# A change to a kernel

A Trainium2 kernel in Tile for eight cores. Each change is traced through the code before it is run; then its result is given, and at the end why.

## The inputs

From the reference program:

~~~python
kernel_name = 'mk_adj_ffn_d1_adj_r2_ac410e'
~~~

The reference program's inputs, by name, type and shape, before any split over the cores:

~~~text
x: bfloat16 [1354, 512]
adj: bfloat16 [1354, 1354]
L0_gnn_weight: bfloat16 [512, 512]
L0_gnn_bias: bfloat16 [512]
L0_ffn_norm_w: bfloat16 [512]
L0_ffn_w_macro: bfloat16 [4, 512]
L0_ffn_w_micro: bfloat16 [4, 2, 512]
L0_ffn_w1: bfloat16 [8, 1024, 512]
L0_ffn_w2: bfloat16 [8, 512, 1024]
~~~

## The kernel

This version passes the check below.

~~~python
import concourse.bass as bass
from concourse import mybir
BF = mybir.dt.bfloat16
F32 = mybir.dt.float32
ACT = mybir.ActivationFunctionType
OP = mybir.AluOpType
AX = mybir.AxisListType
ET = mybir.EngineType
G8 = [list(range(8))]
N, D, E, F = 1354, 512, 8, 1024
T, C = 85, 64
TP = 86
JT = [128] * 10 + [74]
EULER = 2.718281828459045
DA = 256
def input_shard_spec():
    return {}
def kernel(tc, ins, outs):
    nc = tc.nc
    PSUM = bass.MemoryType.PSUM
    with (
        tc.tile_pool(name="sb", bufs=1) as sb,
        tc.tile_pool(name="mm", bufs=4, space=PSUM) as pmm,
        tc.tile_pool(name="mp", bufs=2, space=PSUM) as pmp,
        tc.tile_pool(name="zt", bufs=2, space=PSUM) as pzt,
        tc.manual_schedule(engines={ET.PE, ET.DVE, ET.Activation, ET.Pool, ET.SP}),
    ):
        body(nc, tc, ins, outs, sb, pmm, pmp, pzt)
def body(nc, tc, ins, outs, sb, pmm, pmp, pzt):
    x, adj = ins["x"], ins["adj"]
    wg, bg = ins["L0_gnn_weight"], ins["L0_gnn_bias"]
    nw, wma, wmi = ins["L0_ffn_norm_w"], ins["L0_ffn_w_macro"], ins["L0_ffn_w_micro"]
    w1, w2 = ins["L0_ffn_w1"], ins["L0_ffn_w2"]
    out = outs[0]
    pe, dve, act, pool = nc.tensor, nc.vector, nc.scalar, nc.gpsimd
    def mm():
        return pmm.tile([128, 512], F32, name="mm", tag="mm")
    def tpt():
        return pmm.tile([128, 1024], BF, name="tpt", tag="mm")
    def mpt():
        return pmp.tile([128, 512], F32, name="mp", tag="mp")
    def ztt():
        return pzt.tile([128, 512], F32, name="zt", tag="zt")
    def mat(o, lhsT, rhs, start, stop):
        pe.matmul(o, lhsT=lhsT, rhs=rhs, start=start, stop=stop, skip_group_check=True)
    pact = act.partition_id()
    xa = sb.tile([128, 11, D], BF, name="xa")
    adjr = sb.tile([T, 2, N], BF, name="adjr")
    xo = sb.tile([T, 2, D], BF, name="xo")
    wgs = sb.tile([128, 4, D], BF, name="wgs")
    r13 = sb.tile([13, D], BF, name="r13")
    bgs = sb.tile([1, D], BF, name="bgs")
    w1n = sb.tile([128, 8, D], BF, name="w1n")
    w2n = sb.tile([128, 4, F], BF, name="w2n")
    def load_x(eng, a, b):
        eng.dma_start(out=xa[:, a:b, :], in_=x[a * 128 : b * 128, :].rearrange("(t p) d -> p t d", p=128))
    load_x(nc.sync, 0, 2)
    load_x(nc.sync, 2, 4)
    pw = nc.sync.snap(nc.sync.partition_id())
    load_x(nc.sync, 8, 10)
    nc.sync.dma_start(out=xa[:74, 10, :], in_=x[1280:1354, :])
    nc.sync.dma_start(out=wgs[:], in_=wg[:, :].rearrange("(k p) d -> p k d", p=128))
    nc.sync.dma_start(out=w1n[:], in_=w1[bass.ds(pw, 1), :, :].rearrange("o (t p) d -> p (o t) d", p=128))
    nc.sync.dma_start(out=w2n[:], in_=w2[bass.ds(pw, 1), :, :].rearrange("o (t p) f -> p (o t) f", p=128))
    rs_a = act.snap((pact * 1184) // 7)
    act.dma_start(out=adjr[:], in_=adj[bass.ds(rs_a, 170), :].rearrange("(p h) j -> p h j", h=2))
    load_x(act, 4, 6)
    load_x(act, 6, 8)
    act.dma_start(out=xo[:], in_=x[bass.ds(rs_a, 170), :].rearrange("(p h) d -> p h d", h=2))
    zero = sb.tile([128, D], BF, name="zero")
    dve.memset(zero[:], 0.0)
    ident = sb.tile([128, 128], BF, name="ident")
    pool.memset(ident[:], 0.0)
    pool.affine_select(out=ident[:], in_=ident[:], compare_op=OP.not_equal, fill=1.0, base=0,
                       pattern=[[-1, 128]], channel_multiplier=1)
    eps5 = sb.tile([128, 1], F32, name="eps5")
    pool.memset(eps5[:], 1e-5)
    pool.dma_start(out=r13[0:4, :], in_=wma[:, :])
    pool.dma_start(out=r13[4:12, :], in_=wmi[:, :, :].rearrange("g e d -> (g e) d"))
    pool.dma_start(out=r13[12:13, :], in_=nw[:].unsqueeze(0))
    pool.dma_start(out=bgs[:], in_=bg[:].unsqueeze(0))
    eps6 = sb.tile([128, 1], F32, name="eps6")
    pool.memset(eps6[:], 1e-6)
    ones = sb.tile([128, 170], BF, name="ones")
    pool.memset(ones[:], 1.0)
    omean = sb.tile([128, 128], BF, name="omean")
    pool.memset(omean[:], -1.0 / D)
    tri = sb.tile([T, T], BF, name="tri")
    pool.affine_select(out=tri[:], in_=ones[:T, :T], compare_op=OP.is_ge, fill=0.0, base=0,
                       pattern=[[1, T]], channel_multiplier=-1)
    iot = sb.tile([T, C], BF, name="iot")
    pool.iota(iot[:], pattern=[[1, C]], base=1, channel_multiplier=0, allow_small_or_imprecise_dtypes=True)
    tie = sb.tile([T, 4, 4], F32, name="tie")
    pool.memset(tie[:], 0.0)
    pool.affine_select(out=tie[:], in_=tie[:], compare_op=OP.is_gt, fill=1e-37, base=0,
                       pattern=[[1, 4], [-1, 4]], channel_multiplier=0)
    eul = sb.tile([T, 2, 8], F32, name="eul")
    pool.memset(eul[:], EULER)
    wx = [sb.tile([128, 4, 25], BF, name=f"wx{L}") for L in range(2)]
    pool.memset(wx[0][:, :, 12:13], -1.0 / D)
    pool.memset(wx[1][:, :, 12:13], 0.0)
    warm = sb.tile([128, 1], F32, name="warm")
    act.activation(warm[:], eps5[:], ACT.Sqrt)
    def pe_warm(n):
        w = ztt()
        for i in range(n):
            mat(w[:], zero[:, 0:128], zero[:], True, True)
    st = sb.tile([128, 11, 6], F32, name="st")
    mv = sb.tile([128, 11, 2], F32, name="mv")
    acc = sb.tile([128, 11, 2], F32, name="acc")
    junk = sb.tile([128, D], BF, name="junk")
    rst = sb.tile([128, 11], F32, name="rst")
    adjT = sb.tile([128, 11, 2, T], BF, name="adjT")
    adjS = sb.tile([128, 11, 2 * T], BF, name="adjS")
    def stats(j):
        P = JT[j]
        dve.bn_stats(st[:P, j, :], xa[:P, j, :])
        dve.bn_aggr(mv[:P, j, :], st[:P, j, :])
    def stats_act(j):
        P = JT[j]
        act.activation(junk[:P, :], xa[:P, j, :], ACT.Identity, accum_out=acc[:P, j, 0:1])
        act.activation(junk[:P, :], xa[:P, j, :], ACT.Square, accum_out=acc[:P, j, 1:2])
        pool.tensor_tensor(mv[:P, j, 0:1], acc[:P, j, 0:1], acc[:P, j, 0:1], OP.mult)
        pool.tensor_scalar(mv[:P, j, 0:1], mv[:P, j, 0:1], 1.0 / (D * D), None, OP.mult)
        pool.tensor_scalar(mv[:P, j, 1:2], acc[:P, j, 1:2], 1.0 / D, None, OP.mult)
        pool.tensor_tensor(mv[:P, j, 1:2], mv[:P, j, 1:2], mv[:P, j, 0:1], OP.subtract)
    def sqrt(j0, j1):
        P = JT[j0]
        act.activation(rst[:P, j0:j1], mv[:P, j0:j1, 1], ACT.Sqrt, bias=eps5[:P, :])
    def recip(j0, j1):
        P = JT[j0]
        dve.reciprocal(rst[:P, j0:j1], rst[:P, j0:j1])
    def scale(eng, *js):
        for j in js:
            P = JT[j]
            eng.tensor_scalar(adjS[:P, j, :], adjT[:P, j].rearrange("p h t -> p (h t)"), rst[:P, j : j + 1], None, OP.mult)
    def adj_tr(a, b):
        t = tpt()
        P = JT[a]
        for j in range(a, b):
            for h in range(2):
                o = ((j - a) * 2 + h) * TP
                pe.transpose(t[:P, o : o + T], adjr[:, h, j * 128 : j * 128 + P], ident[:T, :T])
        act.copy(adjT[:P, a:b].rearrange("p j h t -> p (j h) t"),
                 t[:P, 0 : (b - a) * 2 * TP].rearrange("p (j t) -> p j t", t=TP)[:, :, 0:T])
    ax = [mm(), mm()]
    def ax_mm(*js):
        for j in js:
            P = JT[j]
            for k in range(4):
                mat(ax[k // 2][:, (k % 2) * 170 : (k % 2) * 170 + 170], xa[:P, j, k * 128 : (k + 1) * 128],
                    adjS[:P, j], j == 0 and k % 2 == 0, j == 10)
    pe_warm(10)
    stats(0)
    stats(1)
    stats(2)
    stats_act(3)
    sqrt(0, 3)
    recip(0, 3)
    adj_tr(0, 4)
    sqrt(3, 4)
    scale(pool, 0, 1, 2)
    stats(4)
    recip(3, 4)
    scale(pool, 3)
    adj_tr(4, 8)
    stats(5)
    sqrt(4, 6)
    adj_tr(8, 10)
    adj_tr(10, 11)
    ax_mm(0, 1, 2, 3)
    stats(8)
    recip(4, 6)
    scale(pool, 4, 5)
    sqrt(8, 9)
    stats_act(9)
    stats(6)
    recip(8, 9)
    scale(pool, 8)
    ax_mm(4, 5, 8)
    wrT = sb.tile([128, 4, 13], F32, name="wrT")
    t = tpt()
    for k in range(4):
        pe.transpose(t[:, k * 14 : k * 14 + 13], r13[:, k * 128 : (k + 1) * 128], ident[:13, :13])
    wrf = sb.tile([128, 4, 12], F32, name="wrf")
    stats(7)
    sqrt(9, 10)
    sqrt(6, 8)
    dve.tensor_copy(wrT[:], t[:, 0:56].rearrange("p (k c) -> p k c", c=14)[:, :, 0:13])
    recip(9, 10)
    scale(pool, 9)
    stats(10)
    sqrt(10, 11)
    recip(6, 8)
    scale(dve, 6, 7)
    xtp = [ztt(), ztt()]
    for db in range(4):
        o = (db % 2) * 170
        mat(xtp[db // 2][:, o : o + 170], bgs[0:1, db * 128 : (db + 1) * 128], ones[0:1, 0:170], db % 2 == 0, False)
        for h in range(2):
            mat(xtp[db // 2][:, o + h * T : o + h * T + T], xo[:, h, db * 128 : (db + 1) * 128], ident[:T, :T], False, False)
    ax_mm(9, 6, 7)
    recip(10, 11)
    scale(dve, 10)
    ax_mm(10)
    pool.tensor_tensor(wrf[:], wrT[:, :, 0:12], wrT[:, :, 12:13].to_broadcast([128, 4, 12]), OP.mult)
    pool.tensor_copy(wx[1][:, :, 0:12], wrf[:])
    pool.tensor_tensor(wx[1][:, :, 13:25], wrf[:], wx[1][:, :, 0:12], OP.subtract)
    wcm = mm()
    for k in range(4):
        mat(wcm[0:1, :], omean[:, 0:1], wgs[:, k, :], k == 0, k == 3)
    wm = mm()
    for k in range(4):
        mat(wm[:, 0:25], omean[:], wx[1][:, k, :], k == 0, k == 3)
    axT = sb.tile([128, 4, 2 * T], BF, name="axT")
    act.copy(axT[:, 0:2, :].rearrange("p k t -> p (k t)"), ax[0][:, 0:340])
    dve.tensor_copy(axT[:, 2:4, :].rearrange("p k t -> p (k t)"), ax[1][:, 0:340])
    wcs = sb.tile([1, D], BF, name="wcs")
    act.copy(wcs[:], wcm[0:1, :])
    cm = mm()
    for k in range(4):
        mat(cm[0:1, 0:170], ones[:, 0:1], axT[:, k, :], k == 0, k == 3)
    wms = sb.tile([128, 25], F32, name="wms")
    wc = sb.tile([128, 4, 12], F32, name="wc")
    dve.tensor_copy(wms[:], wm[:, 0:25])
    cs = sb.tile([1, 2 * T], BF, name="cs")
    dve.tensor_copy(cs[:], cm[0:1, 0:170])
    pool.tensor_tensor(wms[:, 0:12], wms[:, 0:12], wms[:, 13:25], OP.add)
    pool.tensor_tensor(wc[:], wrf[:], wms[:, 0:12].unsqueeze(1).to_broadcast([128, 4, 12]), OP.add)
    pool.tensor_copy(wx[0][:, :, 0:12], wc[:])
    pool.tensor_tensor(wx[0][:, :, 13:25], wc[:], wx[0][:, :, 0:12], OP.subtract)
    for db in range(4):
        o = (db % 2) * 170
        for k in range(4):
            mat(xtp[db // 2][:, o : o + 170], wgs[:, k, db * 128 : (db + 1) * 128], axT[:, k, :], False, False)
        if db % 2:
            for d2 in (db - 1, db):
                o = (d2 % 2) * 170
                mat(xtp[db // 2][:, o : o + 170], wcs[0:1, d2 * 128 : (d2 + 1) * 128], cs[:], False, True)
    w1T = sb.tile([128, 4, F], BF, name="w1T")
    w2T = sb.tile([128, 8, D], BF, name="w2T")
    def w_tr(i, t):
        if i < 4:
            for f in range(8):
                pe.transpose(t[:, f * 128 : (f + 1) * 128], w1n[:, f, i * 128 : (i + 1) * 128], ident[:])
        else:
            f0 = 2 * (i - 4)
            for f in range(2):
                for k in range(4):
                    pe.transpose(t[:, f * 512 + k * 128 : f * 512 + (k + 1) * 128],
                                 w2n[:, k, (f0 + f) * 128 : (f0 + f + 1) * 128], ident[:])
    def w_out(i, t, eng):
        f0 = 2 * (i - 4)
        dst = w1T[:, i, :] if i < 4 else w2T[:, f0 : f0 + 2, :].rearrange("p f d -> p (f d)")
        if eng is act:
            act.copy(dst, t[:])
        else:
            eng.tensor_copy(dst, t[:])
    sel_st = [dict(), dict()]
    def evac_zT(L, zt):
        s = sel_st[L]
        s["zT"] = sb.tile([128, 4, 2 * T], BF, name=f"zT{L}")
        return s["zT"]
    def logits(L, lg, ks, first, last):
        zT = sel_st[L]["zT"]
        for h in range(2):
            for k in ks:
                mat(lg[:T, h * 32 : h * 32 + 25], zT[:, k, h * T : (h + 1) * T], wx[L][:, k, :],
                    first and h == 0 and k == ks[0], last and k == ks[-1])
    def select(L, lg, between, after):
        s = sel_st[L]
        ls = sb.tile([T, 2, 12], F32, name=f"ls{L}")
        df = sb.tile([T, 2, 4, 4], F32, name=f"df{L}")
        rank = sb.tile([T, 2, 4], F32, name=f"rank{L}")
        sel = sb.tile([T, 2, 4, 2], F32, name=f"sel{L}")
        mask = sb.tile([T, 2, 4, 2], BF, name=f"mask{L}")
        lgv = lg[:T, 0:64].rearrange("p (h c) -> p h c", h=2)
        lo = s["lo"] = sb.tile([T, 2, 13], F32, name=f"lo{L}")
        dve.tensor_copy(lo[:], lgv[:, :, 12:25])
        dve.tensor_tensor(ls[:], lgv[:, :, 0:12], lo[:, :, 1:13], OP.add)
        l = ls[:, :, 0:4]
        m = ls[:, :, 4:12].rearrange("p h (g e) -> p h g e", e=2)
        dve.tensor_tensor(df[:], l.unsqueeze(2).to_broadcast([T, 2, 4, 4]), l.unsqueeze(3).to_broadcast([T, 2, 4, 4]), OP.subtract)
        dve.tensor_tensor(sel[:, :, :, 0], m[:, :, :, 0], m[:, :, :, 1], OP.is_ge)
        dve.tensor_tensor(df[:], df[:], tie[:].unsqueeze(1).to_broadcast([T, 2, 4, 4]), OP.is_ge)
        dve.tensor_tensor(sel[:, :, :, 1], m[:, :, :, 0], m[:, :, :, 1], OP.is_lt)
        dve.tensor_reduce(rank[:], df[:], AX.X, OP.add)
        dve.scalar_tensor_tensor(mask[:], rank[:].unsqueeze(3).to_broadcast([T, 2, 4, 2]), 2.0, sel[:], OP.is_lt, OP.mult)
        mk = mask[:].rearrange("p h g e -> p h (g e)")
        between()
        cum = mm()
        mat(cum[:T, 0:8], tri[:], mk[:, 0, :], True, True)
        mat(cum[:T, 8:16], tri[:], mk[:, 1, :], True, False)
        mat(cum[:T, 8:16], ones[:T, :T], mk[:, 0, :], False, True)
        pos = sb.tile([T, 2, 8], BF, name=f"pos{L}")
        S = sb.tile([T, 2, 4, 8, 16], BF, name=f"S{L}")
        after()
        dve.tensor_tensor(pos[:], cum[:T, 0:16].rearrange("p (h e) -> p h e", h=2), mk, OP.mult)
        s.update(ls=ls, l=l, m=m, rank=rank, sel=sel, pos=pos, S=S)
    def onehot(L, h, eng=dve, s0=0, s1=4):
        s = sel_st[L]
        sh = [T, s1 - s0, 8, 16]
        eng.tensor_tensor(s["S"][:, h, s0:s1], s["pos"][:, h, :].unsqueeze(1).unsqueeze(3).to_broadcast(sh),
                          iot[:].rearrange("p (s c) -> p s c", c=16)[:, s0:s1].unsqueeze(2).to_broadcast(sh), OP.is_equal)
    def dispatch(L, zn, during):
        s = sel_st[L]
        S = s["S"]
        cp = [mm() for k in range(4)]
        comp = [sb.tile([128, 8, 2, 4, 16], BF, name=f"comp{L}{i}") for i in range(2)]
        recv = [sb.tile([128, 8, 2, C], BF, name=f"recv{L}{i}") for i in range(2)]
        with tc.collective(replica_groups=G8, shared_outs=[recv[0][:], recv[1][:]], sems=2) as cc:
            for k in range(4):
                mat(cp[k][:], zn[0][:, k * 128 : (k + 1) * 128], S[:, 0].rearrange("p s e c -> p (s e c)"), True, False)
            for k in range(4):
                mat(cp[k][:], zn[1][:, k * 128 : (k + 1) * 128], S[:, 1].rearrange("p s e c -> p (s e c)"), False, True)
            n = [0, 0]
            for i in range(2):
                for kk in range(2):
                    k = 2 * i + kk
                    src = cp[k][:].rearrange("p (s e c) -> p e s c", s=4, e=8)
                    nws = wrT[:, k, 12:13]
                    if kk:
                        dve.tensor_scalar(comp[i][:, :, kk], src, nws, None, OP.mult)
                    else:
                        act.activation(comp[i][:, :, kk], src, ACT.Identity, scale=nws)
                n[i] = cc.remote_dma_broadcast_einops(recv[i][:].rearrange("p r k c -> p r (k c)"),
                                                      comp[i][:].rearrange("p e k s c -> p e (k s c)"),
                                                      remote_sem=cc.sems[i], rearrange="R p S f -> S p R f")
            for i in range(2):
                cc.wait_inc(cc.sems[i], n[i], acquire=[recv[i][:]])
            during()
        return recv
    def weights(L, r):
        s = sel_st[L]
        l, m, rank, sel, S = s["l"], s["m"], s["rank"], s["sel"], s["S"]
        mx = sb.tile([T, 2], F32, name=f"mx{L}")
        ex = sb.tile([T, 2, 4], F32, name=f"ex{L}")
        sm = sb.tile([T, 2], F32, name=f"sm{L}")
        um = sb.tile([T, 2, 4], F32, name=f"um{L}")
        ue = sb.tile([T, 2, 4, 2], F32, name=f"ue{L}")
        cw = sb.tile([T, 2, 8], F32, name=f"cw{L}")
        ud = sb.tile([T, 2, 4], F32, name=f"ud{L}")
        rb = lambda n: r.unsqueeze(2).to_broadcast([T, 2, n])
        dve.tensor_reduce(mx[:], l, AX.X, OP.max)
        dve.tensor_reduce(um[:], m, AX.X, OP.max)
        dve.tensor_tensor(ex[:], l, mx[:].unsqueeze(2).to_broadcast([T, 2, 4]), OP.subtract)
        dve.tensor_tensor(ue[:], m, um[:].unsqueeze(3).to_broadcast([T, 2, 4, 2]), OP.subtract)
        dve.tensor_tensor(ex[:], ex[:], rb(4), OP.mult)
        dve.tensor_tensor(ue[:], ue[:], r.unsqueeze(2).unsqueeze(3).to_broadcast([T, 2, 4, 2]), OP.mult)
        pool.tensor_tensor(ex[:], eul[:, :, 0:4], ex[:], OP.pow)
        pool.tensor_tensor(ue[:].rearrange("p h g e -> p h (g e)"), eul[:], ue[:].rearrange("p h g e -> p h (g e)"), OP.pow)
        dve.tensor_reduce(sm[:], ex[:], AX.X, OP.add)
        dve.reciprocal(sm[:], sm[:])
        dve.tensor_tensor(ex[:], ex[:], sm[:].unsqueeze(2).to_broadcast([T, 2, 4]), OP.mult)
        dve.scalar_tensor_tensor(ex[:], rank[:], 2.0, ex[:], OP.is_lt, OP.mult)
        dve.tensor_reduce(sm[:], ex[:], AX.X, OP.add)
        dve.tensor_scalar(sm[:], sm[:], 1e-9, None, OP.add)
        dve.reciprocal(sm[:], sm[:])
        dve.tensor_tensor(ex[:], ex[:], sm[:].unsqueeze(2).to_broadcast([T, 2, 4]), OP.mult)
        dve.tensor_reduce(um[:], ue[:], AX.X, OP.add)
        dve.reciprocal(um[:], um[:])
        dve.tensor_scalar(ud[:], um[:], 1e-9, None, OP.add)
        dve.reciprocal(ud[:], ud[:])
        dve.tensor_tensor(um[:], um[:], ud[:], OP.mult)
        dve.tensor_tensor(ex[:], ex[:], um[:], OP.mult)
        dve.tensor_tensor(cw[:].rearrange("p h (g e) -> p h g e", e=2), ex[:].unsqueeze(3).to_broadcast([T, 2, 4, 2]), sel[:], OP.mult)
        Sw = sb.tile([T, 2, 4, 8, 16], BF, name=f"Sw{L}")
        for h in range(2):
            dve.tensor_tensor(Sw[:, h], S[:, h], cw[:, h, :].unsqueeze(1).unsqueeze(3).to_broadcast([T, 4, 8, 16]), OP.mult)
        s["Sw"] = Sw
    def make_P(L):
        s = sel_st[L]
        Pm = sb.tile([128, 4, 2, T], BF, name=f"Pm{L}")
        t = tpt()
        for ss in range(4):
            for h in range(2):
                o = (ss * 2 + h) * TP
                pe.transpose(t[:, o : o + T], s["Sw"][:, h, ss].rearrange("p e c -> p (e c)"), ident[:T, :T])
        dve.tensor_copy(Pm[:].rearrange("p s h t -> p (s h) t"), t[:, 0 : 8 * TP].rearrange("p (j t) -> p j t", t=TP)[:, :, 0:T])
        s["Pm"] = Pm
    def mlp_h(L, recv, mid):
        hT = sb.tile([128, 8, 4, 8, 16], BF, name=f"hT{L}")
        NB = 4
        def half(f, i, hp):
            for kk in range(2):
                k = 2 * i + kk
                mat(hp[:], w1T[:, k, f * 128 : (f + 1) * 128], recv[i][:, :, kk, :], k == 0, k == 3)
        def evac(f, hp):
            act.activation(hT[:, f].rearrange("p s r c -> p r s c"), hp[:].rearrange("p (r s c) -> p r s c", r=8, s=4), ACT.Silu)
        hps = [mm() for f in range(NB)]
        for f in range(NB):
            half(f, 0, hps[f])
        for f in range(NB):
            half(f, 1, hps[f])
            evac(f, hps[f])
        for f in range(NB, 8):
            hp = mm()
            half(f, 0, hp)
            half(f, 1, hp)
            evac(f, hp)
            if f == 6:
                mid()
        return hT
    def mlp_y(L, hT):
        yr = [sb.tile([128, 4, w], BF, name=f"yr{L}{i}") for i, w in enumerate((DA, D - DA))]
        ys = [sb.tile([128, 4, w], BF, name=f"ys{L}{i}") for i, w in enumerate((DA, D - DA))]
        with tc.collective(replica_groups=G8, shared_outs=[yr[0][:], yr[1][:]], sems=2) as cc:
            n = [0, 0]
            for i, (c0, c1) in enumerate(((0, DA), (DA, D))):
                for s in range(4):
                    yp = mm()
                    for f in range(8):
                        mat(yp[:, 0 : c1 - c0], hT[:, f, s].rearrange("p r c -> p (r c)"), w2T[:, f, c0:c1], f == 0, f == 7)
                    if s % 2:
                        dve.tensor_copy(ys[i][:, s, :], yp[:, 0 : c1 - c0])
                    else:
                        act.copy(ys[i][:, s, :], yp[:, 0 : c1 - c0])
                n[i] = cc.remote_dma_broadcast_einops(yr[i][:], ys[i][:], remote_sem=cc.sems[i], rearrange="R (S c) s d -> S (R c) s d")
            for i in range(2):
                cc.wait_inc(cc.sems[i], n[i], acquire=[yr[i][:]])
        return yr
    zT = evac_zT(0, xtp)
    act.copy(zT[:, 0:2, :].rearrange("p k t -> p (k t)"), xtp[0][:, 0:340])
    act.copy(zT[:, 2, :], xtp[1][:, 0:170])
    dve.tensor_copy(zT[:, 3, :], xtp[1][:, 170:340])
    x1p = pmp.tile([128, 1024], BF, name="x1p", tag="mp")
    lg = mm()
    for k in (0, 1, 2, 3):
        if k == 3:
            logits(0, lg, range(4), True, True)
        for h in range(2):
            pe.transpose(x1p[:T, h * D + k * 128 : h * D + (k + 1) * 128], zT[:, k, h * T : (h + 1) * T], ident[:])
    wt = [tpt(), pzt.tile([128, 1024], BF, name="wt1", tag="zt"), pzt.tile([128, 1024], BF, name="wt2", tag="zt"),
          pmp.tile([128, 1024], BF, name="wt3", tag="mp")]
    x1s = sb.tile([T, 2, D], BF, name="x1s")
    ss = sb.tile([T, 2], F32, name="ss0")
    m2 = sb.tile([T, 2], F32, name="m20")
    rq = sb.tile([T, 2, 2], F32, name="rq")
    nmr = sb.tile([T, 2, 2], F32, name="nmr")
    for h in range(2):
        act.activation(junk[:T, :], x1p[:T, h * D : (h + 1) * D], ACT.Square, accum_out=ss[:, h : h + 1])
    act.copy(x1s[:].rearrange("p h d -> p (h d)"), x1p[:T, :])
    def between0():
        w_tr(0, wt[0])
        w_out(0, wt[0], act)
    def after0():
        nm = sel_st[0]["lo"][:, :, 0]
        dve.tensor_tensor(m2[:], nm, nm, OP.mult)
        dve.scalar_tensor_tensor(ss[:], ss[:], 1.0 / D, m2[:], OP.mult, OP.subtract)
        dve.tensor_scalar(rq[:, 0, :], ss[:], 1e-5, None, OP.add)
        dve.scalar_tensor_tensor(rq[:, 1, :], rq[:, 0, :], 1e-6, ss[:], OP.mult, OP.add)
        act.activation(rq[:], rq[:], ACT.Sqrt)
        for i in range(1, 4):
            w_tr(i, wt[i])
    select(0, lg, between0, after0)
    dve.reciprocal(rq[:], rq[:])
    dve.tensor_tensor(nmr[:], rq[:], sel_st[0]["lo"][:, :, 0].unsqueeze(1).to_broadcast([T, 2, 2]), OP.mult)
    onehot(0, 0)
    onehot(0, 1)
    rs1, rr = rq[:, 0, :], rq[:, 1, :]
    zn = [sb.tile([T, D], BF, name=f"zn0{h}") for h in range(2)]
    act.activation(zn[0][:], x1s[:, 0, :], ACT.Identity, bias=nmr[:, 1, 0:1], scale=rr[:, 0:1])
    dve.tensor_scalar(zn[1][:], x1s[:, 1, :], rr[:, 1:2], nmr[:, 1, 1:2], OP.mult, OP.add)
    w_out(1, wt[1], act)
    w_out(2, wt[2], dve)
    w_out(3, wt[3], dve)
    zh = sb.tile([T, 2, D], BF, name="zh")
    mp, ztp = [], []
    def during0():
        for i in range(4, 8):
            t = pzt.tile([128, 1024], BF, name=f"wt{i}", tag="zt")
            w_tr(i, t)
            w_out(i, t, dve if i % 2 == 0 else act)
        act.activation(zh[:, 0, :], x1s[:, 0, :], ACT.Identity, bias=nmr[:, 0, 0:1], scale=rs1[:, 0:1])
        dve.tensor_scalar(zh[:, 1, :], x1s[:, 1, :], rs1[:, 1:2], nmr[:, 0, 1:2], OP.mult, OP.add)
        mp.extend([mpt(), mpt()])
        ztp.extend([ztt(), ztt()])
        for h in range(2):
            mat(mp[h][:T, :], ident[:T, :T], zh[:, h, :], True, False)
        for db in range(4):
            for h in range(2):
                o = (db % 2) * 170 + h * T
                mat(ztp[db // 2][:, o : o + T], zh[:, h, db * 128 : (db + 1) * 128], ident[:T, :T], db % 2 == 0 and h == 0, False)
    recv = dispatch(0, zn, during0)
    weights(0, rr)
    hT = mlp_h(0, recv, lambda: make_P(0))
    act.activation(warm[:], eps5[:], ACT.Sqrt)
    yr = mlp_y(0, hT)
    Pm = sel_st[0]["Pm"]
    zT = evac_zT(1, ztp)
    ss1 = sb.tile([T, 2, 2], F32, name="ss1")
    lg = mm()
    r1 = sb.tile([T, 2], F32, name="r1")
    def mixT(i):
        for db in (0, 1) if i == 0 else (2, 3):
            o = (db % 2) * 170
            for s in range(4):
                mat(ztp[db // 2][:, o : o + 170], yr[i][:, s, (db % 2) * 128 : (db % 2 + 1) * 128],
                    Pm[:, s].rearrange("p h t -> p (h t)"), False, s == 3)
    def mix(i, h):
        c0, c1 = ((0, DA), (DA, D))[i]
        for s in range(4):
            mat(mp[h][:T, c0:c1], Pm[:, s, h, :], yr[i][:, s, :], False, s == 3)
        act.activation(junk[:T, c0:c1], mp[h][:T, c0:c1], ACT.Square, accum_out=ss1[:, h, i : i + 1])
    mixT(0)
    act.copy(zT[:, 0:2, :].rearrange("p k t -> p (k t)"), ztp[0][:, 0:340])
    mix(0, 0)
    mix(0, 1)
    logits(1, lg, range(0, 2), True, False)
    mixT(1)
    act.copy(zT[:, 2, :], ztp[1][:, 0:170])
    dve.tensor_copy(zT[:, 3, :], ztp[1][:, 170:340])
    mix(1, 0)
    logits(1, lg, range(2, 4), False, True)
    mix(1, 1)
    zn = [sb.tile([T, D], BF, name=f"zn1{h}") for h in range(2)]
    def between1():
        pe_warm(4)
        dve.tensor_reduce(r1[:], ss1[:], AX.X, OP.add)
        act.activation(r1[:], r1[:], ACT.Sqrt, scale=1.0 / D, bias=eps6[:T, :])
    def after1():
        dve.reciprocal(r1[:], r1[:])
        for h in range(2):
            act.activation(zn[h][:], mp[h][:T, :], ACT.Identity, scale=r1[:, h : h + 1])
    select(1, lg, between1, after1)
    onehot(1, 0)
    onehot(1, 1)
    pe_warm(5)
    xz = sb.tile([T, 2, D], F32, name="xz")
    def during1():
        act.activation(warm[:], eps5[:], ACT.Silu)
        pe_warm(8)
        for h in range(2):
            dve.tensor_tensor(xz[:, h, :], mp[h][:T, :], x1s[:, h, :], OP.add)
    recv = dispatch(1, zn, during1)
    weights(1, r1[:])
    hT = mlp_h(1, recv, lambda: make_P(1))
    yr = mlp_y(1, hT)
    Pm = sel_st[1]["Pm"]
    dst = out[0:1183, :].rearrange("(b t) d -> b t d", b=7)
    for i, (c0, c1) in enumerate(((0, DA), (DA, D))):
        w = c1 - c0
        ob = sb.tile([T, 2, w], BF, name=f"ob{i}")
        og = sb.tile([T, 8, 2, w], BF, name=f"og{i}")
        with tc.collective(replica_groups=G8, shared_outs=[og[:]], sems=1) as cc:
            for h in range(2):
                mo = mpt()
                for s in range(4):
                    mat(mo[:T, 0:w], Pm[:, s, h, :], yr[i][:, s, :], s == 0, s == 3)
                dve.tensor_tensor(ob[:, h, :], mo[:T, 0:w], xz[:, h, c0:c1], OP.add)
            n = cc.remote_dma_broadcast_einops(og[:], ob[:], remote_sem=cc.sems[0], repeat="R p h d -> S p R h d")
            cc.wait_inc(cc.sems[0], n, acquire=[og[:]])
        for h in range(2):
            (nc.sync if h == 0 else act).dma_start(out=dst[:, 0:168, c0:c1].rearrange("b (p h) d -> h p b d", h=2)[h], in_=og[0:84, 0:7, h, :])
        nc.sync.dma_start(out=out[1184:1354, c0:c1].rearrange("(p h) d -> p h d", h=2), in_=og[:, 7])
        act.dma_start(out=dst[:, 168:169, c0:c1].rearrange("b t d -> t b d"), in_=og[84:85, 0:7, 0, :])
        nc.sync.dma_start(out=out[1183:1184, c0:c1], in_=og[84:85, 6, 1, :])
~~~

## The check

Each version is built for the chip and then run in the instruction-level simulator with its race detector on. The run must end, and the outputs must be finite and agree with the reference within bounds. A version can fail by a data race, a semaphore race, a deadlock, NaN or inf, wrong values, a read of memory that it has not written, or a refusal by the build. The simulator fills memory that was never written with NaN and refuses most reads of bytes that still belong to an earlier tile. Tile gives a tile its slot at its first write; tiles of one tag take their slots in the order in which the code first writes them, while other ready work may be reordered; a deadlock over slots is found when the kernel is built.

## Change 1, to the kernel above

~~~diff
--- before.py
+++ after.py
@@ -58,15 +58,16 @@
     load_x(nc.sync, 2, 4)
     pw = nc.sync.snap(nc.sync.partition_id())
     load_x(nc.sync, 8, 10)
+    load_x(nc.sync, 6, 8)
     nc.sync.dma_start(out=xa[:74, 10, :], in_=x[1280:1354, :])
+    rs_s = nc.sync.snap((pw * 1184) // 7)
+    nc.sync.dma_start(out=xo[:], in_=x[bass.ds(rs_s, 170), :].rearrange("(p h) d -> p h d", h=2))
     nc.sync.dma_start(out=wgs[:], in_=wg[:, :].rearrange("(k p) d -> p k d", p=128))
     nc.sync.dma_start(out=w1n[:], in_=w1[bass.ds(pw, 1), :, :].rearrange("o (t p) d -> p (o t) d", p=128))
     nc.sync.dma_start(out=w2n[:], in_=w2[bass.ds(pw, 1), :, :].rearrange("o (t p) f -> p (o t) f", p=128))
     rs_a = act.snap((pact * 1184) // 7)
     act.dma_start(out=adjr[:], in_=adj[bass.ds(rs_a, 170), :].rearrange("(p h) j -> p h j", h=2))
     load_x(act, 4, 6)
-    load_x(act, 6, 8)
-    act.dma_start(out=xo[:], in_=x[bass.ds(rs_a, 170), :].rearrange("(p h) d -> p h d", h=2))
     zero = sb.tile([128, D], BF, name="zero")
     dve.memset(zero[:], 0.0)
     ident = sb.tile([128, 128], BF, name="ident")
@@ -101,6 +102,9 @@
     pool.memset(wx[1][:, :, 12:13], 0.0)
     warm = sb.tile([128, 1], F32, name="warm")
     act.activation(warm[:], eps5[:], ACT.Sqrt)
+    def pe_warm_on(w, n):
+        for i in range(n):
+            mat(w[:, 64:512], zero[:, 0:128], zero[:, 64:512], False, True)
     def pe_warm(n):
         w = ztt()
         for i in range(n):
@@ -110,7 +114,6 @@
     acc = sb.tile([128, 11, 2], F32, name="acc")
     junk = sb.tile([128, D], BF, name="junk")
     rst = sb.tile([128, 11], F32, name="rst")
-    adjT = sb.tile([128, 11, 2, T], BF, name="adjT")
     adjS = sb.tile([128, 11, 2 * T], BF, name="adjS")
     def stats(j):
         P = JT[j]
@@ -118,31 +121,36 @@
         dve.bn_aggr(mv[:P, j, :], st[:P, j, :])
     def stats_act(j):
         P = JT[j]
-        act.activation(junk[:P, :], xa[:P, j, :], ACT.Identity, accum_out=acc[:P, j, 0:1])
-        act.activation(junk[:P, :], xa[:P, j, :], ACT.Square, accum_out=acc[:P, j, 1:2])
-        pool.tensor_tensor(mv[:P, j, 0:1], acc[:P, j, 0:1], acc[:P, j, 0:1], OP.mult)
-        pool.tensor_scalar(mv[:P, j, 0:1], mv[:P, j, 0:1], 1.0 / (D * D), None, OP.mult)
-        pool.tensor_scalar(mv[:P, j, 1:2], acc[:P, j, 1:2], 1.0 / D, None, OP.mult)
-        pool.tensor_tensor(mv[:P, j, 1:2], mv[:P, j, 1:2], mv[:P, j, 0:1], OP.subtract)
+        act.activation(junk[:P, :], xa[:P, j, :], ACT.Identity, scale=1.0 / D, accum_out=acc[:P, j, 0:1])
+        act.activation(junk[:P, :], xa[:P, j, :], ACT.Square, scale=D ** -0.5, accum_out=acc[:P, j, 1:2])
+    def var_dve(j):
+        P = JT[j]
+        dve.tensor_tensor(acc[:P, j, 0:1], acc[:P, j, 0:1], acc[:P, j, 0:1], OP.mult)
+        dve.tensor_tensor(mv[:P, j, 1:2], acc[:P, j, 1:2], acc[:P, j, 0:1], OP.subtract)
     def sqrt(j0, j1):
         P = JT[j0]
         act.activation(rst[:P, j0:j1], mv[:P, j0:j1, 1], ACT.Sqrt, bias=eps5[:P, :])
     def recip(j0, j1):
         P = JT[j0]
         dve.reciprocal(rst[:P, j0:j1], rst[:P, j0:j1])
-    def scale(eng, *js):
+    adj_bank = {}
+    def adj_tr(t, a, b):
+        for j in range(a, b):
+            P = JT[j]
+            for h in range(2):
+                o = ((j - a) * 2 + h) * TP
+                adj_bank[j] = t, o - h * TP
+                pe.transpose(t[:P, o : o + T], adjr[:, h, j * 128 : j * 128 + P], ident[:T, :T])
+    def evac(eng, *js):
         for j in js:
             P = JT[j]
-            eng.tensor_scalar(adjS[:P, j, :], adjT[:P, j].rearrange("p h t -> p (h t)"), rst[:P, j : j + 1], None, OP.mult)
-    def adj_tr(a, b):
-        t = tpt()
-        P = JT[a]
-        for j in range(a, b):
-            for h in range(2):
-                o = ((j - a) * 2 + h) * TP
-                pe.transpose(t[:P, o : o + T], adjr[:, h, j * 128 : j * 128 + P], ident[:T, :T])
-        act.copy(adjT[:P, a:b].rearrange("p j h t -> p (j h) t"),
-                 t[:P, 0 : (b - a) * 2 * TP].rearrange("p (j t) -> p j t", t=TP)[:, :, 0:T])
+            t, o = adj_bank[j]
+            src = t[:P, o : o + 2 * TP].rearrange("p (h t) -> p h t", t=TP)[:, :, 0:T]
+            dst = adjS[:P, j, :].rearrange("p (h t) -> p h t", h=2)
+            if eng is act:
+                act.activation(dst, src, ACT.Identity, scale=rst[:P, j : j + 1])
+            else:
+                dve.tensor_scalar(dst, src, rst[:P, j : j + 1], None, OP.mult)
     ax = [mm(), mm()]
     def ax_mm(*js):
         for j in js:
@@ -156,62 +164,57 @@
     stats(2)
     stats_act(3)
     sqrt(0, 3)
+    var_dve(3)
     recip(0, 3)
-    adj_tr(0, 4)
-    sqrt(3, 4)
-    scale(pool, 0, 1, 2)
+    adj_tr(pmp.tile([128, 1024], BF, name="at0", tag="mp"), 0, 5)
+    adj_tr(pmp.tile([128, 1024], BF, name="at1", tag="mp"), 5, 10)
+    adj_tr(tpt(), 10, 11)
+    evac(act, 0, 1, 2)
     stats(4)
-    recip(3, 4)
-    scale(pool, 3)
-    adj_tr(4, 8)
     stats(5)
-    sqrt(4, 6)
-    adj_tr(8, 10)
-    adj_tr(10, 11)
-    ax_mm(0, 1, 2, 3)
+    stats_act(9)
+    sqrt(3, 6)
+    ax_mm(0, 1, 2)
+    pe_warm(3)
     stats(8)
-    recip(4, 6)
-    scale(pool, 4, 5)
-    sqrt(8, 9)
-    stats_act(9)
+    recip(3, 6)
+    evac(act, 3, 4, 5)
     stats(6)
-    recip(8, 9)
-    scale(pool, 8)
-    ax_mm(4, 5, 8)
+    var_dve(9)
+    sqrt(8, 10)
+    sqrt(6, 7)
+    stats_act(7)
+    ax_mm(3, 4, 5)
+    stats(10)
+    recip(8, 10)
+    recip(6, 7)
+    evac(dve, 8, 9, 6)
+    sqrt(10, 11)
     wrT = sb.tile([128, 4, 13], F32, name="wrT")
+    wrf = sb.tile([128, 4, 12], F32, name="wrf")
     t = tpt()
     for k in range(4):
         pe.transpose(t[:, k * 14 : k * 14 + 13], r13[:, k * 128 : (k + 1) * 128], ident[:13, :13])
-    wrf = sb.tile([128, 4, 12], F32, name="wrf")
-    stats(7)
-    sqrt(9, 10)
-    sqrt(6, 8)
-    dve.tensor_copy(wrT[:], t[:, 0:56].rearrange("p (k c) -> p k c", c=14)[:, :, 0:13])
-    recip(9, 10)
-    scale(pool, 9)
-    stats(10)
-    sqrt(10, 11)
-    recip(6, 8)
-    scale(dve, 6, 7)
     xtp = [ztt(), ztt()]
     for db in range(4):
         o = (db % 2) * 170
         mat(xtp[db // 2][:, o : o + 170], bgs[0:1, db * 128 : (db + 1) * 128], ones[0:1, 0:170], db % 2 == 0, False)
         for h in range(2):
             mat(xtp[db // 2][:, o + h * T : o + h * T + T], xo[:, h, db * 128 : (db + 1) * 128], ident[:T, :T], False, False)
-    ax_mm(9, 6, 7)
+    wcm = pmp.tile([128, 512], F32, name="wcm", tag="mp")
+    for k in range(4):
+        mat(wcm[0:1, :], omean[:, 0:1], wgs[:, k, :], k == 0, k == 3)
+    ax_mm(8, 9, 6)
     recip(10, 11)
-    scale(dve, 10)
-    ax_mm(10)
+    var_dve(7)
+    sqrt(7, 8)
+    recip(7, 8)
+    evac(act, 10, 7)
+    dve.tensor_copy(wrT[:], t[:, 0:56].rearrange("p (k c) -> p k c", c=14)[:, :, 0:13])
+    ax_mm(7, 10)
     pool.tensor_tensor(wrf[:], wrT[:, :, 0:12], wrT[:, :, 12:13].to_broadcast([128, 4, 12]), OP.mult)
     pool.tensor_copy(wx[1][:, :, 0:12], wrf[:])
     pool.tensor_tensor(wx[1][:, :, 13:25], wrf[:], wx[1][:, :, 0:12], OP.subtract)
-    wcm = mm()
-    for k in range(4):
-        mat(wcm[0:1, :], omean[:, 0:1], wgs[:, k, :], k == 0, k == 3)
-    wm = mm()
-    for k in range(4):
-        mat(wm[:, 0:25], omean[:], wx[1][:, k, :], k == 0, k == 3)
     axT = sb.tile([128, 4, 2 * T], BF, name="axT")
     act.copy(axT[:, 0:2, :].rearrange("p k t -> p (k t)"), ax[0][:, 0:340])
     dve.tensor_copy(axT[:, 2:4, :].rearrange("p k t -> p (k t)"), ax[1][:, 0:340])
@@ -220,19 +223,23 @@
     cm = mm()
     for k in range(4):
         mat(cm[0:1, 0:170], ones[:, 0:1], axT[:, k, :], k == 0, k == 3)
+    cs = sb.tile([1, 2 * T], BF, name="cs")
+    dve.tensor_copy(cs[:], cm[0:1, 0:170])
+    wm = mm()
     wms = sb.tile([128, 25], F32, name="wms")
     wc = sb.tile([128, 4, 12], F32, name="wc")
-    dve.tensor_copy(wms[:], wm[:, 0:25])
-    cs = sb.tile([1, 2 * T], BF, name="cs")
-    dve.tensor_copy(cs[:], cm[0:1, 0:170])
-    pool.tensor_tensor(wms[:, 0:12], wms[:, 0:12], wms[:, 13:25], OP.add)
-    pool.tensor_tensor(wc[:], wrf[:], wms[:, 0:12].unsqueeze(1).to_broadcast([128, 4, 12]), OP.add)
-    pool.tensor_copy(wx[0][:, :, 0:12], wc[:])
-    pool.tensor_tensor(wx[0][:, :, 13:25], wc[:], wx[0][:, :, 0:12], OP.subtract)
     for db in range(4):
         o = (db % 2) * 170
         for k in range(4):
             mat(xtp[db // 2][:, o : o + 170], wgs[:, k, db * 128 : (db + 1) * 128], axT[:, k, :], False, False)
+        if db == 0:
+            for k in range(4):
+                mat(wm[:, 0:25], omean[:], wx[1][:, k, :], k == 0, k == 3)
+            dve.tensor_copy(wms[:], wm[:, 0:25])
+            pool.tensor_tensor(wms[:, 0:12], wms[:, 0:12], wms[:, 13:25], OP.add)
+            pool.tensor_tensor(wc[:], wrf[:], wms[:, 0:12].unsqueeze(1).to_broadcast([128, 4, 12]), OP.add)
+            pool.tensor_copy(wx[0][:, :, 0:12], wc[:])
+            pool.tensor_tensor(wx[0][:, :, 13:25], wc[:], wx[0][:, :, 0:12], OP.subtract)
         if db % 2:
             for d2 in (db - 1, db):
                 o = (d2 % 2) * 170
@@ -430,7 +437,7 @@
             logits(0, lg, range(4), True, True)
         for h in range(2):
             pe.transpose(x1p[:T, h * D + k * 128 : h * D + (k + 1) * 128], zT[:, k, h * T : (h + 1) * T], ident[:])
-    wt = [tpt(), pzt.tile([128, 1024], BF, name="wt1", tag="zt"), pzt.tile([128, 1024], BF, name="wt2", tag="zt"),
+    wt = [None, pzt.tile([128, 1024], BF, name="wt1", tag="zt"), pzt.tile([128, 1024], BF, name="wt2", tag="zt"),
           pmp.tile([128, 1024], BF, name="wt3", tag="mp")]
     x1s = sb.tile([T, 2, D], BF, name="x1s")
     ss = sb.tile([T, 2], F32, name="ss0")
@@ -439,10 +446,8 @@
     nmr = sb.tile([T, 2, 2], F32, name="nmr")
     for h in range(2):
         act.activation(junk[:T, :], x1p[:T, h * D : (h + 1) * D], ACT.Square, accum_out=ss[:, h : h + 1])
-    act.copy(x1s[:].rearrange("p h d -> p (h d)"), x1p[:T, :])
     def between0():
-        w_tr(0, wt[0])
-        w_out(0, wt[0], act)
+        pe_warm_on(lg, 2)
     def after0():
         nm = sel_st[0]["lo"][:, :, 0]
         dve.tensor_tensor(m2[:], nm, nm, OP.mult)
@@ -453,25 +458,29 @@
         for i in range(1, 4):
             w_tr(i, wt[i])
     select(0, lg, between0, after0)
+    onehot(0, 0)
     dve.reciprocal(rq[:], rq[:])
     dve.tensor_tensor(nmr[:], rq[:], sel_st[0]["lo"][:, :, 0].unsqueeze(1).to_broadcast([T, 2, 2]), OP.mult)
-    onehot(0, 0)
     onehot(0, 1)
     rs1, rr = rq[:, 0, :], rq[:, 1, :]
     zn = [sb.tile([T, D], BF, name=f"zn0{h}") for h in range(2)]
-    act.activation(zn[0][:], x1s[:, 0, :], ACT.Identity, bias=nmr[:, 1, 0:1], scale=rr[:, 0:1])
-    dve.tensor_scalar(zn[1][:], x1s[:, 1, :], rr[:, 1:2], nmr[:, 1, 1:2], OP.mult, OP.add)
+    for h in range(2):
+        act.activation(zn[h][:], x1p[:T, h * D : (h + 1) * D], ACT.Identity, bias=nmr[:, 1, h : h + 1], scale=rr[:, h : h + 1])
     w_out(1, wt[1], act)
     w_out(2, wt[2], dve)
-    w_out(3, wt[3], dve)
     zh = sb.tile([T, 2, D], BF, name="zh")
     mp, ztp = [], []
     def during0():
-        for i in range(4, 8):
-            t = pzt.tile([128, 1024], BF, name=f"wt{i}", tag="zt")
+        act.activation(warm[:], eps5[:], ACT.Silu)
+        w_out(3, wt[3], dve)
+        for i, pl, tg in ((0, pmm, "mm"), (4, pmm, "mm"), (5, pzt, "zt"), (6, pzt, "zt"), (7, pmm, "mm")):
+            t = pl.tile([128, 1024], BF, name=f"wt{i}", tag=tg)
             w_tr(i, t)
-            w_out(i, t, dve if i % 2 == 0 else act)
-        act.activation(zh[:, 0, :], x1s[:, 0, :], ACT.Identity, bias=nmr[:, 0, 0:1], scale=rs1[:, 0:1])
+            w_out(i, t, act if i in (0, 6) else dve)
+        act.copy(x1s[:].rearrange("p h d -> p (h d)"), x1p[:T, :])
+    def mid0():
+        make_P(0)
+        dve.tensor_scalar(zh[:, 0, :], x1s[:, 0, :], rs1[:, 0:1], nmr[:, 0, 0:1], OP.mult, OP.add)
         dve.tensor_scalar(zh[:, 1, :], x1s[:, 1, :], rs1[:, 1:2], nmr[:, 0, 1:2], OP.mult, OP.add)
         mp.extend([mpt(), mpt()])
         ztp.extend([ztt(), ztt()])
@@ -483,7 +492,7 @@
                 mat(ztp[db // 2][:, o : o + T], zh[:, h, db * 128 : (db + 1) * 128], ident[:T, :T], db % 2 == 0 and h == 0, False)
     recv = dispatch(0, zn, during0)
     weights(0, rr)
-    hT = mlp_h(0, recv, lambda: make_P(0))
+    hT = mlp_h(0, recv, mid0)
     act.activation(warm[:], eps5[:], ACT.Sqrt)
     yr = mlp_y(0, hT)
     Pm = sel_st[0]["Pm"]
~~~

### Trace

1. The hunks in order.
 - Loads: `xa` 6:8 and `xo` move from the ACT queue to the SP queue, with a new register `rs_s`.
 - New `pe_warm_on(w, n)` writes `w[:, 64:512]`.
 - `adjT` is dropped.
 - `stats_act` puts its scale into the activation, and `var_dve` replaces the Pool arithmetic on `acc` and `mv`.
 - `adj_tr` fills given PSUM tiles `at0`, `at1` (tag "mp") and one "mm" tile. `evac` scales from PSUM straight to `adjS`.
 - The tile schedule 0..10 is reordered, `wcm` moves to tag "mp", and `wm` moves into the db loop.
 - `wt[0]` moves from `between0` to `during0`. `between0` becomes `pe_warm_on(lg, 2)`.
 - `zn` reads `x1p` in PSUM, and the `x1s` copy moves to `during0`.
 - Tiles 0, 4, 7 use tag "mm". `mid0` now makes `zh`, `mp`, `ztp`.

2. Loads. Does `xa` stay covered? SP has 0:2, 2:4, 8:10, 6:8 and row 10; ACT has 4:6. All 11 tiles are loaded once. `rs_s` is `(pw * 1184) // 7`: core 0 gives 0 and core 7 gives 1184, and 1184 + 170 = 1354 = N, in bounds. It equals the `rs_a` rows of `adjr`, so `xo` and `adjr` agree. Closed.

3. Statistics. `Identity, scale=1.0 / D` sums to the mean, and `Square, scale=D ** -0.5` sums x²/D. `var_dve` squares the mean in place and writes `mv[:P, j, 1:2]`. `mv[..., 0]` for 3, 7, 9 is no longer written; `sqrt` reads `mv[:P, j0:j1, 1]` only. Closed.

4. Is each `mv` and `rst` written before use?
 - `sqrt(0, 3)`: stats 0, 1, 2.
 - `sqrt(3, 6)`: `var_dve(3)` and stats 4, 5, all earlier.
 - `sqrt(8, 10)`: `stats(8)` and `var_dve(9)`, after `stats_act(9)`.
 - `sqrt(6, 7)`: `stats(6)`. `sqrt(10, 11)`: `stats(10)`, 74 rows.
 - `sqrt(7, 8)`: `var_dve(7)`.
 - Each `recip` follows its `sqrt`, and each `evac` its `recip`: 0–2, then 3–5, then 8, 9, 6, then 10, 7.
 Every cross-engine edge points backward in the program, so engines in program order cannot close a cycle here.

5. Transposes. `at0` holds j = 0..4. The first offset is 0, the middle (j = 2) 344, the last (j = 4, h = 1) 688 + 86 = 774, ending at 859: under 1024 bf16, one bank. `at1` repeats this for 5..9. `adj_bank[j]` stores `o - h * TP`, which is 344 for j = 2 at both h. The Trainium skill says an odd 2-byte transpose count zeroes the next half-word; TP = 86 leaves that slot free, and `[:, :, 0:T]` skips it. For j = 10, P = 74 in both places. ACT and DVE may read bf16 PSUM, and `rst` is a legal per-partition scale. Closed.

6. Do ACT and DVE collide in `at1`? ACT reads j = 5, DVE 8, 9, 6, ACT 7, all one bank. Tile serializes two engines on one bank within a tensor, and that order is program order. No unordered pair remains.

7. Accumulation in `ax`. The order is 0,1,2 / 3,4,5 / 8,9,6 / 7,10. Start is at j == 0 and stop at j == 10, still first and last. All 11 tiles appear once.

8. Slots early on.
 - "mm": the j = 10 tile, `ax[0]`, `ax[1]`, `t` fill four. `cm` needs one; `evac(act, 10, 7)` frees the first without needing `cm`. `wm` can take the slot of `t` or an `ax`, freed by the `wrT` or `axT` copies.
 - "mp": `at0`, `at1`, then `wcm` after `evac(act, 3, 4, 5)`, which depends on nothing after `wcm`. `x1p` and `wt3` follow `at1` and `wcm`, freed by `evac` 7 and the `wcs` copy.
 - "zt": two warm tiles, then `xtp`. No hold is circular.

9. `wm` in the db loop reads `wx[1]`, whose 25 columns are written by Pool before (column 12 by the memset). `wms`, `wc`, `wx[0]` follow, before `logits(0, ...)`. Its bank differs from `xtp`, so the open group there is untouched.

10. `pe_warm_on(lg, 2)`. Does it spoil `lg`? It writes columns 64..511; logits use 0..56 and DVE reads 0..63. The flag is start=False, so the bits of columns 0..63 stay. The DVE reads of `lg` come earlier in `select`, and the same-bank rule orders PE behind them. No later line reads `lg`.

11. Does the added matmul accumulate on foreign bytes? The logits start matmul writes `lg[:T]`, T = 85, so it clears bits for partitions 0–95 only. The warm matmul has 128 stationary columns and also writes partitions 96–127, whose bits come from the bank's earlier tile. If that was an `ax` tile, columns 64..339 are set and zeros are added to its old values; if it was `t`, its 2-byte transposes cleared the bits and zeros overwrite. The products are zero and no instruction reads that area out. Whether the simulator counts such an add as a read of an earlier tile's bytes is not settled by the printed lines. This stays open as a risk, with no numerical effect.

12. Slots in the middle.
 - "mm": `lg`, `cum`, then four `cp`. `lg` ends with the warm matmuls and `cum` with `pos`, both before `dispatch`. `wt0`, `wt4`, `wt7` wait for `cp` tiles, which the `comp` copies free ahead of `during()`. "mm" again: `hps` needs all four, freed by the `comp` copies and by `w_out`.
 - "zt": `wt1`, `wt2` after the `zT` copies; `wt5`, `wt6` after `w_out(1)`, `w_out(2)`; `ztp` in `mid0` after `w_out` 5 and 6.
 - "mp": `x1p` lives until the `x1s` copy in `during0`, and `wt3` until `w_out(3, wt[3], dve)`. `mp` is first written in `mid0`, later. No deadlock.

13. Completeness of weights: `w_tr` 1, 2, 3 in `after0`, then 0, 4, 5, 6, 7 in `during0`. Every `w_out` comes before `mlp_h`, which reads all of `w1T`. `wt[0]` is None but only indices 1..3 are used. Closed.

14. `zn` from `x1p`: same bytes that `x1s` copied, with bias `nmr[:, 1, h]` and scale `rr[:, h]` as before. `x1s` is written in `during0`, ahead of `zh` in `mid0` and `xz` in `during1`. `mid0` runs at f == 6, after `weights(0, rr)` wrote `Sw`, so `make_P` has its input. `mp` and `ztp` are filled before `mlp_y` and `mixT`; the later `False` matmuls add to the same started groups. Closed.

15. SBUF falls by `adjT`, and no new SBUF tile is added. Weighing: order, slots, banks and arithmetic close. The riskiest new access is the warm matmul on partitions 96–127 of `lg`; what closes its effect is that `lgv = lg[:T, 0:64]` is the only read. The forecast is a pass, with a read-of-foreign-bytes refusal as the main alternative.

Verdict before the run: it passes the check (chance of passing: 64 in 100).

### Result

The version read memory that it had not written, or went out of bounds.

~~~text
concourse.bass_interp.WorkerFailure: Worker process crashed during simulation: 1 (exit code 1), 2 (exit code 1), 3 (exit code 1), 4 (exit code 1), 5 (exit code 1), 6 (exit code 1), 7 (exit code 1), 8 (exit code 1)
Worker 1 raised RuntimeError: Attempt to read data for psum tensor mm_391 (id: 15) accessed memory that's potentially conflicting with
- mm_173 (line 37, id: 1)
(The other workers' errors are in this exception's `raised`, and on stderr.)
~~~

## Trying a fix

Step 11 left this open. Tile mm_391 is likely `lg`, and mm_173 (line 37) an earlier "mm" tile: without start, `pe_warm_on` adds to that tile's bytes on partitions 96–127. The logits are finished, so starting each warm matmul removes the read and keeps its size.

~~~diff
--- before.py
+++ after.py
@@ -105,5 +105,5 @@
     def pe_warm_on(w, n):
         for i in range(n):
-            mat(w[:, 64:512], zero[:, 0:128], zero[:, 64:512], False, True)
+            mat(w[:, 64:512], zero[:, 0:128], zero[:, 64:512], True, True)
     def pe_warm(n):
         w = ztt()
~~~

A starting matmul overwrites, so no old byte of the bank is read. It clears the written-bits of columns 0 to 63 but not their data. The logits group is closed, and both DVE reads of `lg` precede the warm matmuls in program order, with Tile ordering the shared bank. No slot or space total changes. What remains is a fault later in the kernel that the stop at this read hid, or rounding in the new variance. Chance of passing: 86 in 100.

The patched version passed the check.

The run confirms that no read of an earlier tile's bytes is left and that nothing was hidden behind it; the patched version was not run on a chip. Only the start flag of the warm matmuls on `lg` differs, so the refused read was theirs and mm_391 is `lg`. The run does not show which leftover columns were refused. The patch cures the fault, since both warm matmuls now overwrite. It adds no wait and gives up nothing of the change: `pe_warm_on` keeps its size and bank, and its only call is in `between0`.

## Why change 1 failed

The PSUM page of the Trainium skill decides the case: a start flag clears written-bits only in the 32-partition quadrants that its matmul writes, and a matmul without the flag adds wherever a bit is set, which takes the old value as an input. Before the change `lg` was written only on `lg[:T]`, inside the cleared quadrants, and the work in `between0` went to a tile of its own.

A chip would not be harmed by the leftovers: the products are zero, and the only view read out is `lg[:T, 0:64]`.

The trace in hindsight. Step 11 computed the fault: bits cleared on partitions 0–95 only, old bits on 96–127, an `ax` tile's columns 64..339 set. It then left it open with "not settled by the printed lines", and step 15 forecast a pass. It was close to settled: the check states that the simulator refuses most reads of bytes that still belong to an earlier tile, and the PSUM page says that a matmul without the start flag adds where the bit is set. The absence of a numerical effect was weighed as if it decided the check.

Step 10 asked only about columns, flags and order, not partitions. Its "No later line reads `lg`" overlooks the added matmul itself as the reader, and step 15 repeats this when it calls `lgv = lg[:T, 0:64]` the only read.

Step 11's other alternative, the tile `t`, would not have failed on this account where its transposes left bits clear, so the slot mattered. The message rules it out: line 37 is the `return` of `mm()`, while `t` comes from `tpt()`. The patched version passed, so nothing else in the change failed the check.

To carry over. To carry over: when a matmul without the start flag is added to a live PSUM tile, compare its partitions, by 32-row quadrant, with those the tile's start matmul cleared; in an excess quadrant, a bit that an earlier tile left set in a column that the matmul writes makes it a read of the old bytes there, which the simulator refuses where they still belong to an earlier tile, even when zeros are added and nobody reads the sum.
